# A change to a kernel

A Trainium2 kernel in Tile for eight cores. Each change is traced through the code before it is run; then its result is given, and at the end why.

## The inputs

From the reference program:

~~~python
kernel_name = 'mk_adaln_d1_jaxref_r8_e40fb0'
~~~

The reference program's inputs, by name, type and shape, before any split over the cores:

~~~text
L0_attn_x: bfloat16 [2, 1024, 128]
L0_attn_w_aq: bfloat16 [128, 8, 128]
L0_attn_w_ak: bfloat16 [128, 8, 128]
L0_attn_w_av: bfloat16 [128, 8, 128]
L0_attn_w_ao: bfloat16 [8, 128, 128]
L0_ffn_router: bfloat16 [128, 8]
L0_ffn_experts_gate: bfloat16 [8, 128, 64]
L0_ffn_experts_up: bfloat16 [8, 128, 64]
L0_ffn_experts_down: bfloat16 [8, 64, 128]
L0_ffn_shared_gate: bfloat16 [128, 128]
L0_ffn_shared_up: bfloat16 [128, 128]
L0_ffn_shared_down: bfloat16 [128, 128]
L0_c: bfloat16 [2, 128]
L0_wmod: bfloat16 [128, 768]
~~~

## The kernel

This version passes the check below.

~~~python
from types import SimpleNamespace
import numpy as np
import concourse.bass as bass
from concourse import mybir
BF = mybir.dt.bfloat16
FH = mybir.dt.float16
F32 = mybir.dt.float32
I32 = mybir.dt.int32
ACT = mybir.ActivationFunctionType
ALU = mybir.AluOpType
AX = mybir.AxisListType
RG = [list(range(8))]
LO, HI = 1e-30, 1e30
def input_shard_spec():
    hp = ("core_b", "hbm")
    return {
        "L0_attn_x": ("core_a", None, None),
        "L0_attn_w_aq": (None, hp, None),
        "L0_attn_w_ak": (None, hp, None),
        "L0_attn_w_av": (None, hp, None),
        "L0_attn_w_ao": (hp, None, None),
        "L0_c": ("core_a", None),
    }
def _tables():
    pos = np.arange(1024, dtype=np.float32)
    fr = np.power(np.float32(10000.0), -np.arange(64, dtype=np.float32) / np.float32(64)).astype(np.float32)
    rad = (pos[:, None] * fr[None, :]).astype(np.float32).astype(np.float64)
    cos, sin = np.cos(rad).T, np.sin(rad).T
    cs = np.concatenate([cos, cos], 0).reshape(128, 2, 512)
    sn = np.concatenate([-sin, sin], 0).reshape(128, 2, 512)
    return np.ascontiguousarray(np.stack([cs, sn], 2)).astype(np.float16)
def kernel(tc, ins, outs):
    nc = tc.nc
    V, S, G, T = nc.vector, nc.scalar, nc.gpsimd, nc.tensor
    out = outs[0]
    rope_d = nc.inline_tensor(_tables(), name="rope_tab")
    eye = np.zeros((128, 256), np.float16)
    eye[np.arange(128), np.arange(128)] = 1
    eye[0, 128:192] = 1
    eye[1, 192:256] = 1
    i_d = nc.inline_tensor(eye, name="eye16")
    sel = np.zeros((2, 4, 8, 2, 4, 2, 8, 4, 2), np.float16)
    for i in range(4):
        for b in range(2):
            for u in range(8):
                for t in range(2):
                    sel[b, :, u, t, i, b, u, i, t] = 1
    s_d = nc.inline_tensor(sel.reshape(128, 4, 128), name="sel16")
    with tc.sbuf_pool(name="const", bufs=1) as cp, tc.sbuf_pool(name="work", bufs=3) as wk, \
            tc.psum_pool(name="ps", bufs=1) as pp:
        def big(name):
            return pp.tile([128, 1024], F32, name=name, tag="big", bufs=3)
        def fp(shape, name, dt=F32):
            return pp.tile(shape, dt, name=name, tag="fp", bufs=2)
        x_sb = cp.tile([128, 2, 4, 128], BF, name="x_sb")
        xr = ins["L0_attn_x"][0].rearrange("(c p n) m -> p c n m", p=128, n=4)
        c_sb = cp.tile([128, 1], BF, name="c_sb")
        E = cp.tile([128, 256], FH, name="E")
        sel = cp.tile([128, 4, 128], FH, name="sel")
        wmod = cp.tile([128, 768], BF, name="wmod")
        wqk = cp.tile([128, 2, 2, 128], BF, name="wqk")
        wv = cp.tile([128, 2, 128], BF, name="wv")
        wo = cp.tile([128, 2, 128], BF, name="wo")
        rope = cp.tile([128, 2, 2, 512], FH, name="rope")
        rt = cp.tile([128, 8], BF, name="rt")
        wg = cp.tile([128, 5, 128], BF, name="wg")
        wu = cp.tile([128, 5, 128], BF, name="wu")
        wd = cp.tile([128, 5, 128], BF, name="wd")
        xq = cp.tile([128, 8, 128], BF, name="xq")
        ld = nc.sync.dma_start
        nc.scalar.dma_start(out=c_sb[:], in_=ins["L0_c"].rearrange("o m -> m o"))
        ld(out=x_sb[:, 0], in_=xr[:, 0])
        ld(out=x_sb[:, 1], in_=xr[:, 1])
        nc.scalar.dma_start(out=E[:], in_=i_d[:, :])
        ld(out=wmod[:], in_=ins["L0_wmod"][:, :])
        ld(out=wqk[:, 1], in_=ins["L0_attn_w_ak"][:, :, :])
        ld(out=wqk[:, 0], in_=ins["L0_attn_w_aq"][:, :, :])
        ld(out=rope[:, 0], in_=rope_d[:, 0])
        ld(out=wv[:], in_=ins["L0_attn_w_av"][:, :, :])
        ld(out=wo[:], in_=ins["L0_attn_w_ao"].rearrange("h d m -> d h m"))
        ld(out=rope[:, 1], in_=rope_d[:, 1])
        xb = ins["L0_attn_x"][0].rearrange("(n p) m -> p n m", p=128)
        ld(out=rt[:], in_=ins["L0_ffn_router"][:, :])
        ld(out=wg[:, 0:4].rearrange("p a (e d) -> p (a e) d", e=2),
           in_=ins["L0_ffn_experts_gate"].rearrange("e h d -> h e d"))
        ld(out=wg[:, 4], in_=ins["L0_ffn_shared_gate"][:, :])
        ld(out=wu[:, 0:4].rearrange("p a (e d) -> p (a e) d", e=2),
           in_=ins["L0_ffn_experts_up"].rearrange("e h d -> h e d"))
        ld(out=wu[:, 4], in_=ins["L0_ffn_shared_up"][:, :])
        ld(out=wd[:, 0:4], in_=ins["L0_ffn_experts_down"].rearrange("(a e) d h -> (e d) a h", e=2))
        ld(out=wd[:, 4], in_=ins["L0_ffn_shared_down"][:, :])
        ld(out=sel[:], in_=s_d[:, :, :])
        ld(out=xq[:], in_=xb[:, :])
        ident = E[:, 0:128]
        ind = E[0:2, 128:256]
        identb = cp.tile([128, 128], BF, name="identb")
        G.tensor_copy(out=identb[:], in_=ident)
        identF = cp.tile([128, 128], F32, name="identF")
        zt = cp.tile([128, 512], BF, name="zt")
        G.memset(zt[:], 0.0)
        th = cp.tile([128, 1], F32, name="th")
        hc = cp.tile([128, 1], F32, name="hc")
        sc32 = cp.tile([128, 1], F32, name="sc32")
        sch = cp.tile([128, 1], FH, name="sch")
        schb = cp.tile([128, 128], FH, name="schb")
        sc_all = cp.tile([128, 8, 1], F32, name="sc_all")
        def gather_c():
            with tc.collective(replica_groups=RG, shared_outs=[sc_all[:]], sems=1) as cc:
                (recv,) = cc.sems
                cc.remote_dma_broadcast_einops(sc_all[:], sc32[:], remote_sem=recv, repeat="R p f -> S p R f")
                cc.wait_inc(recv, 16, acquire=[sc_all[:]])
        hT = cp.tile([128, 1024], FH, name="hT")
        sa = cp.tile([128, 1], F32, name="sa")
        ca1 = cp.tile([128, 1], F32, name="ca1")
        gaB = cp.tile([128, 128], F32, name="gaB")
        def clamp_in(ps):
            n = ps.shape[1]
            g = wk.tile([128, n], F32, name=f"cl_g{n}")
            S.activation(g[:], ps, ACT.Copy)
            a = wk.tile([128, n], F32, name=f"cl_a{n}")
            S.activation(a[:], ps, ACT.Abs)
            return g, a
        def clamp_out(dst, g, a):
            G.tensor_scalar(out=a[:], in0=a[:], scalar1=0.25, scalar2=3e38, op0=ALU.max, op1=ALU.min)
            s = wk.tile([128, g.shape[1]], F32, name=f"cl_s{g.shape[1]}")
            G.tensor_scalar(out=s[:], in0=g[:], scalar1=0.0, scalar2=2.0, op0=ALU.is_ge, op1=ALU.mult)
            G.tensor_scalar(out=s[:], in0=s[:], scalar1=1.0, scalar2=-1.0, op0=ALU.mult, op1=ALU.add)
            G.tensor_tensor(out=dst, in0=s[:], in1=a[:], op=ALU.mult)
        mv = [cp.tile([128, 4, 2], F32, name=f"mv{c}") for c in range(2)]
        rstd = [cp.tile([128, 4], F32, name=f"rstd{c}") for c in range(2)]
        def interleave(*seqs):
            seqs = list(seqs)
            while seqs:
                for g in list(seqs):
                    if next(g, seqs) is seqs:
                        seqs.remove(g)
        def stats(c):
            sts = [wk.tile([128, 6], F32, name="st", bufs=8) for _ in range(4)]
            for n in range(4):
                V.bn_stats(out=sts[n][:], in_=x_sb[:, c, n])
                yield
            for n in range(4):
                V.bn_aggr(out=mv[c][:, n], in_=sts[n][:])
        nhalf = cp.tile([128, 4], F32, name="nhalf")
        G.memset(nhalf[:], -0.5)
        eps = cp.tile([128, 1], F32, name="eps")
        G.memset(eps[:], 1e-5)
        tmp = cp.tile([128, 2], F32, name="tmp")
        def use_exp():
            S.activation(tmp[:, 0:1], eps[:], ACT.Exp)
        def use_rsqrt():
            S.activation(tmp[:, 1:2], eps[:], ACT.Abs_reciprocal_sqrt)
        def rsqrt_act(dst, var):
            S.activation(dst, var, ACT.Abs_reciprocal_sqrt, bias=eps[:])
        def rsqrt(dst, var, n):
            v = wk.tile([128, n], F32, name="rs_v")
            G.tensor_scalar(out=v[:], in0=var, scalar1=1.0, scalar2=1e-5, op0=ALU.mult, op1=ALU.add)
            G.tensor_tensor(out=dst, in0=v[:], in1=nhalf[:, 0:n], op=ALU.pow)
        def silu_c():
            V.tensor_scalar(out=hc[:], in0=c_sb[:], scalar1=0.5, scalar2=None, op0=ALU.mult)
            yield
            V.scalar_tensor_tensor(out=sc32[:], in0=th[:], scalar=1.0, in1=hc[:], op0=ALU.add, op1=ALU.mult)
            yield
            V.tensor_copy(out=sch[:], in_=sc32[:])
            V.tensor_copy(out=schb[:], in_=sc32[:, 0:1].to_broadcast([128, 128]))
            yield
        def norm1(c, ns=range(4)):
            hns = []
            for n in ns:
                hn = wk.tile([128, 128], FH, name="hn", bufs=8)
                V.tensor_scalar(out=hn[:], in0=x_sb[:, c, n], scalar1=mv[c][:, n, 0:1], scalar2=rstd[c][:, n:n + 1],
                                op0=ALU.subtract, op1=ALU.mult)
                hns.append(hn)
            return hns
        def trans1(hns):
            pt = fp([128, len(hns), 128], "pt", FH)
            for n, hn in enumerate(hns):
                T.transpose(pt[:, n], hn[:], ident)
            return pt
        def mod1(pt, c, n0=0, k=4, eng=V):
            ht = hT[:, 512 * c:512 * c + 512].rearrange("m (p n) -> m p n", n=4)[:, :, n0:n0 + k]
            src = pt[:].rearrange("m n p -> m p n")
            if eng is V:
                V.tensor_scalar(out=ht, in0=src, scalar1=ca1[:], scalar2=sa[:], op0=ALU.mult, op1=ALU.add)
            else:
                S.activation(ht, src, ACT.Identity, scale=ca1[:], bias=sa[:])
        def warm(n, pw=None):
            pw = fp([128, 512], "pw")[:] if pw is None else pw
            for _ in range(n):
                T.matmul(pw, lhsT=zt[:, 0:128], rhs=zt[:], start=True, stop=True)
        wqks = cp.tile([128, 2, 2, 128], BF, name="wqks")
        def swap_halves():
            for w in (1, 0):
                G.tensor_copy(out=wqks[:, w, :, 0:64], in_=wqk[:, w, :, 64:128])
                G.tensor_copy(out=wqks[:, w, :, 64:128], in_=wqk[:, w, :, 0:64])
        qkT = cp.tile([128, 2, 2, 1024], FH, name="qkT")
        vo = cp.tile([128, 8, 2, 129], BF, name="vo")
        G.memset(vo[:, :, :, 128:129], 1.0)
        def rope_in(c, w, h):
            p = big("pj")
            cs = slice(512 * c, 512 * c + 512)
            T.matmul(p[:, 0:512], lhsT=wqk[:, w, h], rhs=hT[:, cs], start=True, stop=True)
            T.matmul(p[:, 512:1024], lhsT=wqks[:, w, h], rhs=hT[:, cs], start=True, stop=True)
            r1 = wk.tile([128, 2, 512], FH, name="r1")
            S.activation(r1[:].rearrange("p a t -> p (a t)"), p[:], ACT.Copy)
            return SimpleNamespace(w=w, h=h, r1=r1)
        def rope_mul(c, r):
            r.r2 = wk.tile([128, 2, 512], FH, name="r2", bufs=4)
            V.tensor_tensor(out=r.r2[:], in0=r.r1[:], in1=rope[:, c], op=ALU.mult)
        def rope_add(c, r, eng):
            eng.tensor_tensor(out=qkT[:, r.w, r.h, 512 * c:512 * c + 512], in0=r.r2[:, 0], in1=r.r2[:, 1], op=ALU.add)
        def proj(c, items, eng):
            rs = [rope_in(c, w, h) for w, h in items]
            for r in rs:
                rope_mul(c, r)
            for r in rs:
                rope_add(c, r, eng)
        wvo = cp.tile([128, 2, 128], FH, name="wvo")
        wvT = cp.tile([128, 2, 128], BF, name="wvT")
        def vfuse1():
            pvt = fp([128, 2, 128], "pvt", BF)
            for h in range(2):
                T.transpose(pvt[:, h], wv[:, h], identb[:])
            V.tensor_copy(out=wvT[:], in_=pvt[:])
        def vfuse2():
            pwv = fp([128, 2, 128], "pwv")
            for h in range(2):
                T.matmul(pwv[:, h], lhsT=wvT[:, h], rhs=wo[:, h], start=True, stop=True)
            V.tensor_tensor(out=wvo[:], in0=pwv[:], in1=gaB[:].unsqueeze(1).to_broadcast([128, 2, 128]), op=ALU.mult)
        def vproj_in(c):
            pv = big("pv")
            for n in range(4):
                j = 4 * c + n
                T.matmul(pv[:, 256 * n:256 * n + 256], lhsT=hT[:, 128 * j:128 * j + 128], rhs=wvo[:], start=True, stop=True)
            return pv
        def vproj_out(c, pv):
            V.tensor_copy(out=vo[:, 4 * c:4 * c + 4, :, 0:128], in_=pv[:].rearrange("p (n h m) -> p n h m", n=4, h=2))
        where = {}
        def scores(c, items, name, s=None, later=False):
            s = big("s") if s is None else s
            pT = cp.tile([128, 1024], BF, name=name)
            col, cuts = 0, []
            for h, j in items:
                q0 = max(512 * c, 128 * j)
                n = 512 * (c + 1) - q0
                diag = j >= 4 * c
                T.matmul(s[:, col:col + n], lhsT=qkT[:, 1, h, 128 * j:128 * j + 128], rhs=qkT[:, 0, h, q0:q0 + n],
                         start=True, stop=True)
                if diag:
                    cuts.append(col)
                where[(h, j, c)] = (pT, col, q0)
                col += n
            S.activation(pT[:, 0:col], s[:, 0:col], ACT.Exp, scale=1.0 / 128)
            def hide():
                for a in cuts:
                    G.affine_select(out=pT[:, a:a + 128], in_=pT[:, a:a + 128], pattern=[[1, 128]], compare_op=ALU.is_ge,
                                    fill=0.0, base=0, channel_multiplier=-1)
            return hide if later else hide()
        rall = cp.tile([128, 8, 2], F32, name="rall")
        def pv(po, i, js, only=(0, 1)):
            c = i // 4
            for h in only:
                for j in js:
                    pT, col, q0 = where[(h, j, c)]
                    o = col + 128 * i - q0
                    T.matmul(po[:, 129 * h:129 * h + 129], lhsT=pT[:, o:o + 128], rhs=vo[:, j, h],
                             start=(h == 0 and j == 0), stop=(h == 1 and j == i))
        def norm_in(pos, i0, pay, on_act=False):
            k = len(pos)
            for n, po in enumerate(pos):
                V.reciprocal(out=rall[:, i0 + n], in_=po[:, 128:258:129])
            ts = [wk.tile([128, 128], F32, name=f"t{n}") for n in range(k)]
            us = [wk.tile([128, 128], F32, name=f"u{n}") for n in range(k)] if on_act else None
            for n, po in enumerate(pos):
                V.scalar_tensor_tensor(out=ts[n][:], in0=po[:, 0:128], scalar=rall[:, i0 + n, 0:1], in1=xq[:, i0 + n],
                                       op0=ALU.mult, op1=ALU.add)
            for n, po in enumerate(pos if on_act else ()):
                S.activation(us[n][:], po[:, 129:257], ACT.Copy, scale=rall[:, i0 + n, 1:2])
            return pos, i0, pay, ts, us
        def norm_out(nrm, engs=None):
            pos, i0, pay, ts, us = nrm
            for n, po in enumerate(pos):
                dst = pay[:, (i0 + n) % 4]
                if us is None:
                    V.scalar_tensor_tensor(out=dst, in0=po[:, 129:257], scalar=rall[:, i0 + n, 1:2], in1=ts[n][:],
                                           op0=ALU.mult, op1=ALU.add)
                else:
                    engs[n].tensor_tensor(out=dst, in0=us[n][:], in1=ts[n][:], op=ALU.add)
        def norm(pos, i0, pay, engs=None):
            norm_out(norm_in(pos, i0, pay, engs is not None), engs)
        def exchange(pay, name):
            rec = cp.tile([128, 4, 128], FH, name=name)
            with tc.collective(replica_groups=RG, shared_outs=[rec[:]], sems=1) as cc:
                (recv,) = cc.sems
                cc.remote_dma_broadcast_einops(rec[:], pay[:], remote_sem=recv,
                                               rearrange="R (S v) i f -> S (R v) i f")
                cc.wait_inc(recv, 16, acquire=[rec[:]])
            return rec
        sbr = cp.tile([2, 128], FH, name="sbr")
        cbB = cp.tile([128, 128], F32, name="cbB")
        sc2 = cp.tile([128, 2], FH, name="sc2")
        sc2b = cp.tile([128, 2, 64], FH, name="sc2b")
        def mod2s():
            V.tensor_copy(out=sc2[:], in_=sc_all[:, 0:8:4, 0])
            V.tensor_copy(out=sc2b[:], in_=sc_all[:, 0:8:4, 0].unsqueeze(2).to_broadcast([128, 2, 64]))
        def mod2a():
            pm = fp([128, 512], "pm2")
            T.matmul(pm[0:2, 0:128], lhsT=sc2[:], rhs=wmod[:, 384:512], start=True, stop=True)
            T.matmul(pm[:, 128:256], lhsT=sc2b[:], rhs=wmod[:, 512:640], start=True, stop=True)
            T.matmul(pm[:, 256:258], lhsT=wmod[:, 640:768], rhs=sc2[:], start=True, stop=True)
            clamp_out(gT[:, 0], *clamp_in(pm[:, 256:258]))
            V.tensor_copy(out=sbr[:], in_=pm[0:2, 0:128])
            V.tensor_scalar(out=cbB[:], in0=pm[:, 128:256], scalar1=1.0, scalar2=None, op0=ALU.add)
        gT = cp.tile([128, 2, 2], F32, name="gT")
        gTB = cp.tile([128, 2, 2, 64], F32, name="gTB")
        gb2 = cp.tile([128, 2, 128], F32, name="gb2")
        gbB, gbr = gb2[:, 0], gb2[:, 1]
        def mod2b():
            V.reciprocal(out=gT[:, 1], in_=gT[:, 0])
            G.tensor_copy(out=gTB[:], in_=gT[:].unsqueeze(3).to_broadcast([128, 2, 2, 64]))
        def mod2c():
            pg = fp([128, 2, 128], "pgb")
            for k in range(2):
                T.matmul(pg[:, k], lhsT=gTB[:, k].rearrange("p b t -> p (b t)"), rhs=identF[:], start=True, stop=True)
            return pg
        def ffn_ln(rec, f, on_act=False, px=None, copy=False):
            px = fp([128, 128], "px")[:] if px is None else px
            for i in range(4):
                T.matmul(px, lhsT=sel[:, i], rhs=rec[:, i], start=(i == 0), stop=(i == 3))
            if copy:
                xs = wk.tile([128, 128], F32, name="xs")
                S.activation(xs[:], px, ACT.Copy)
                px = xs[:]
                yield
            mvb = wk.tile([128, 2], F32, name="mvb")
            rs2 = wk.tile([128, 1], F32, name="rs2")
            st = wk.tile([128, 6], F32, name="st", bufs=8)
            V.bn_stats(out=st[:], in_=px)
            yield
            V.bn_aggr(out=mvb[:], in_=st[:])
            yield
            f.hc = wk.tile([128, 128], FH, name="hc2")
            V.scalar_tensor_tensor(out=f.hc[:], in0=px, scalar=mvb[:, 0:1], in1=cbB[:], op0=ALU.subtract, op1=ALU.mult)
            yield
            f.x2 = wk.tile([128, 128], FH, name="x2")
            if not on_act:
                rsqrt(rs2[:], mvb[:, 1:2], 1)
            f.mvb = mvb
            f.px = px
            f.rs2 = rs2
        def ffn_d(f):
            f.D = wk.tile([128, 128], FH, name="D")
            V.tensor_scalar(out=f.D[:], in0=ident, scalar1=f.rs2[:], scalar2=None, op0=ALU.mult)
        def ffn_x2(f, eng=V):
            eng.tensor_tensor(out=f.x2[:], in0=f.px, in1=gbr, op=ALU.mult)
        def ffn_h2(f, eng, ph=None):
            ph = fp([128, 128], "ph")[:] if ph is None else ph
            T.matmul(ph, lhsT=sbr[:], rhs=ind, start=True, stop=False)
            T.matmul(ph, lhsT=f.hc[:], rhs=f.D[:], start=False, stop=True)
            f.h2 = wk.tile([128, 128], FH, name="h2")
            if eng is V:
                V.tensor_copy(out=f.h2[:], in_=ph)
            else:
                S.activation(f.h2[:], ph, ACT.Copy)
        def ffn_pl(f, pl=None):
            f.pl = fp([128, 8], "pl")[:] if pl is None else pl
            T.matmul(f.pl, lhsT=f.h2[:], rhs=rt[:], start=True, stop=True)
        def ffn_gu(f):
            f.pg = big("pg") if f.pg is None else f.pg
            for a in range(5):
                T.matmul(f.pg[:, 128 * a:128 * a + 128], lhsT=wg[:, a], rhs=f.h2[:], start=True, stop=True)
            f.pu = big("pu")
            for a in range(5):
                T.matmul(f.pu[:, 128 * a:128 * a + 128], lhsT=wu[:, a], rhs=f.h2[:], start=True, stop=True)
        def ffn_nm(f):
            f.nm = wk.tile([128, 1], F32, name="nm")
            V.tensor_reduce(out=f.nm[:], in_=f.pl, axis=AX.X, op=ALU.max, negate=True)
            f.m8 = wk.tile([128, 8], F32, name="m8")
            V.max(out=f.m8[:], in_=f.pl)
        def ffn_router(f, mid=None):
            if f.m8 is None:
                ffn_nm(f)
            nm, m8 = f.nm, f.m8
            ex = wk.tile([128, 8], F32, name="ex")
            sm = wk.tile([128, 1], F32, name="sm")
            S.activation(ex[:], f.pl, ACT.Exp, bias=nm[:], accum_out=sm[:])
            rs = wk.tile([128, 1], F32, name="rs")
            V.reciprocal(out=rs[:], in_=sm[:])
            em = wk.tile([128, 8], F32, name="em")
            V.scalar_tensor_tensor(out=em[:], in0=f.pl, scalar=m8[:, 1:2], in1=ex[:], op0=ALU.is_ge, op1=ALU.mult)
            f.cfx = wk.tile([128, 8, 64], FH, name="cfx")
            V.tensor_scalar(out=f.cfx[:], in0=em[:].unsqueeze(2).to_broadcast([128, 8, 64]), scalar1=rs[:], scalar2=None,
                            op0=ALU.mult)
        CUT = ((0, 256), (256, 640))
        def ffn_tg(f):
            f.tg = []
            for a, b in CUT:
                t = wk.tile([128, b - a], F32, name=f"tg{a}")
                S.activation(t[:], f.pg[:, a:b], ACT.Tanh, scale=0.5)
                f.tg.append(t)
        def ffn_us(f, eng):
            f.us = wk.tile([128, 640], BF, name="us")
            S.activation(f.us[:], f.pu[:, 0:640], ACT.Copy)
        def ffn_pc(f):
            f.pc = pc = fp([128, 4, 128], "pc")
            for a in range(4):
                T.matmul(pc[:, a], lhsT=f.cfx[:, 2 * a:2 * a + 2], rhs=ident, start=True, stop=True)
        def ffn_g1(f):
            f.g1 = []
            for t, (a, b) in zip(f.tg, CUT):
                g = wk.tile([128, b - a], BF, name=f"g1{a}")
                V.scalar_tensor_tensor(out=g[:], in0=t[:], scalar=1.0, in1=f.pg[:, a:b], op0=ALU.add, op1=ALU.mult)
                f.g1.append(g)
        def ffn_cB(f):
            f.cB = wk.tile([128, 512], BF, name="cB")
            S.activation(f.cB[:], f.pc[:].rearrange("p a t -> p (a t)"), ACT.Copy)
        def ffn_ac1(f, eng):
            f.ac = []
            for g, (a, b) in zip(f.g1, CUT):
                t = wk.tile([128, b - a], BF, name=f"ac{a}")
                eng.tensor_tensor(out=t[:], in0=f.us[:, a:b], in1=g[:], op=ALU.mult)
                f.ac.append(t)
        def ffn_ac2(f, eng, parts=(0, 1)):
            for i in parts:
                t, (a, b) = f.ac[i], CUT[i]
                n = min(b, 512) - a
                eng.tensor_tensor(out=t[:, 0:n], in0=t[:, 0:n], in1=f.cB[:, a:a + n], op=ALU.mult)
        def ffn_pd(f, pd):
            f.pd = pd
            T.matmul(pd, lhsT=ident, rhs=f.x2[:], start=True, stop=False)
            for a in (4, 0, 1, 2, 3):
                t, o = (f.ac[0], 128 * a) if a < 2 else (f.ac[1], 128 * a - 256)
                T.matmul(pd, lhsT=t[:, o:o + 128], rhs=wd[:, a], start=False, stop=(a == 3))
        def ffn_y(f, pool=False):
            y = wk.tile([128, 128], BF, name="y")
            if pool:
                t = wk.tile([128, 128], F32, name="yt")
                S.activation(t[:], f.pd, ACT.Copy)
                G.tensor_tensor(out=y[:], in0=t[:], in1=gbB, op=ALU.mult)
                return y
            V.tensor_tensor(out=y[:], in0=f.pd, in1=gbB, op=ALU.mult)
            return y
        def ffn_rest(f, mid=None, ok=None):
            ffn_tg(f)
            ffn_us(f, S)
            if mid is not None:
                mid()
            ffn_pc(f)
            ffn_g1(f)
            ffn_cB(f)
            pw = fp([128, 512], "pw")
            if ok is not None:
                warm(3, pw[:])
                sum_flag(pw, ok)
            pd = fp([128, 128], "pd")
            ffn_ac1(f, V)
            ffn_ac2(f, V)
            ffn_pd(f, pd[:])
            y = ffn_y(f)
            if ok is not None:
                sum_flag2(pw)
            return y
        def ffn(rec):
            f = SimpleNamespace(pg=None, m8=None)
            interleave(ffn_ln(rec, f))
            ffn_d(f)
            ffn_x2(f)
            ffn_h2(f, V)
            ffn_pl(f)
            ffn_gu(f)
            ffn_router(f)
            return ffn_rest(f)
        def finish(items, between=None):
            parts = [(cp.tile([64, 8, 128], BF, name=f"{nm}{b}"), y[64 * b:64 * b + 64], k, b)
                     for y, k, nm in items for b in range(2)]
            with tc.collective(replica_groups=RG, shared_outs=[p[0][:] for p in parts], sems=len(parts)) as cc:
                for n, (ys, src, _, _) in enumerate(parts):
                    cc.remote_dma_broadcast_einops(ys[:], src, remote_sem=cc.sems[n], repeat="R (u a) m -> S (R u) a m",
                                                   sizes={"u": 8})
                for n, (ys, _, _, _) in enumerate(parts):
                    cc.wait_inc(cc.sems[n], 16, acquire=[ys[:]])
            for n, (ys, _, k, b) in enumerate(parts):
                nc.sync.dma_start(
                    out=out[b, 512 * k:512 * k + 512].rearrange("(i q t) m -> q i (t m)", q=64, t=2),
                    in_=ys[:].rearrange("q (i t) m -> q i (t m)", t=2))
            if between is not None:
                between()
        def check_range():
            g1 = wk.tile([128, 16], F32, name="ok1")
            rv = rall[:].rearrange("p i h -> p (i h)")
            V.tensor_scalar(out=g1[:], in0=rv, scalar1=LO, scalar2=None, op0=ALU.is_gt)
            g2 = wk.tile([128, 16], F32, name="ok2")
            cnt = cp.tile([128, 1], F32, name="cnt")
            call = cp.tile([128, 8, 1], F32, name="call")
            def upper():
                V.scalar_tensor_tensor(out=g2[:], in0=rv, scalar=HI, in1=g1[:], op0=ALU.is_lt, op1=ALU.mult)
            def rest():
                V.tensor_reduce(out=cnt[:], in_=g2[:], axis=AX.X, op=ALU.add)
                with tc.collective(replica_groups=RG, shared_outs=[call[:]], sems=1) as cc:
                    (recv,) = cc.sems
                    cc.remote_dma_broadcast_einops(call[:], cnt[:], remote_sem=recv, repeat="R p f -> S p R f")
                    cc.wait_inc(recv, 16, acquire=[call[:]])
                return call
            return upper, rest
        ones = cp.tile([128, 1], F32, name="ones")
        G.memset(ones[:], 1.0)
        bad = cp.tile([1, 1], I32, name="bad")
        def sum_flag(pt, call):
            T.matmul(pt[0:1, 0:8], lhsT=ones[:], rhs=call[:, :, 0], start=True, stop=True)
        def sum_flag2(pt):
            tot = wk.tile([1, 1], F32, name="tot")
            V.tensor_reduce(out=tot[:], in_=pt[0:1, 0:8], axis=AX.X, op=ALU.add)
            V.tensor_scalar(out=bad[:], in0=tot[:], scalar1=-1.0, scalar2=16384.0, op0=ALU.mult, op1=ALU.add)
        def load_flag():
            return nc.values_load(bad[0:1, 0:1], min_val=0, max_val=16384)
        def slow_block(i, maskb, pay):
            nk = 128 * (i + 1)
            po = big("po")
            for h in range(2):
                s = big("s")
                for c0 in range(0, nk, 512):
                    c1 = min(nk, c0 + 512)
                    last = c1 == nk
                    T.matmul(s[:, c0:c1], lhsT=qkT[:, 0, h, nk - 128:nk], rhs=qkT[:, 1, h, c0:c1], start=True, stop=not last)
                    if last:
                        T.matmul(s[:, nk - 128:nk], lhsT=identb[:], rhs=maskb[:], start=False, stop=True)
                nm = wk.tile([128, 1], F32, name="nm")
                V.tensor_reduce(out=nm[:], in_=s[:, 0:nk], axis=AX.X, op=ALU.max, negate=True)
                nms = wk.tile([128, 1], F32, name="nms")
                V.tensor_scalar(out=nms[:], in0=nm[:], scalar1=1.0 / 128, scalar2=None, op0=ALU.mult)
                p = wk.tile([128, 1024], BF, name="p_s")
                S.activation(p[:, 0:nk], s[:, 0:nk], ACT.Exp, bias=nms[:], scale=1.0 / 128)
                pt = fp([128, 8, 128], "ptp", BF)
                for j in range(i + 1):
                    T.transpose(pt[:, j], p[:, 128 * j:128 * j + 128], identb[:])
                pT = wk.tile([128, 8, 128], BF, name="pT_s")
                V.tensor_copy(out=pT[:, 0:i + 1], in_=pt[:, 0:i + 1])
                for j in range(i + 1):
                    T.matmul(po[:, 129 * h:129 * h + 129], lhsT=pT[:, j], rhs=vo[:, j, h], start=(j == 0), stop=(j == i))
            norm([po], i, pay)
        def slow():
            maskb = cp.tile([128, 128], BF, name="maskb")
            G.memset(maskb[:], 0.0)
            G.affine_select(out=maskb[:], in_=maskb[:], pattern=[[-1, 128]], compare_op=ALU.is_ge, fill=-1.28e32,
                            base=0, channel_multiplier=1)
            for k in range(2):
                pay = cp.tile([128, 4, 128], FH, name=f"payS{k}")
                for i in range(4):
                    slow_block(4 * k + i, maskb, pay)
                finish([(ffn(exchange(pay, f"recS{k}")), k, f"yallS{k}")])
        payA = cp.tile([128, 4, 128], FH, name="payA")
        payB = cp.tile([128, 4, 128], FH, name="payB")
        ET = mybir.EngineType
        with tc.manual_schedule(engines={ET.PE, ET.Activation, ET.DVE, ET.Pool}):
            pw = fp([128, 512], "pw")
            warm(7, pw[:])
            S.activation(th[:], c_sb[:], ACT.Tanh, scale=0.5)
            interleave(stats(0), silu_c())
            pm = big("pm")
            for j in range(2):
                T.matmul(pm[:, j:j + 1], lhsT=wmod[:, 128 * j:128 * j + 128], rhs=sch[:], start=True, stop=True)
            T.matmul(pm[:, 128:256], lhsT=schb[:], rhs=wmod[:, 256:384], start=True, stop=True)
            use_rsqrt()
            rsqrt_act(rstd[0][:], mv[0][:, :, 1])
            use_exp()
            swap_halves()
            gather_c()
            G.tensor_copy(out=identF[:], in_=ident)
            s1 = stats(1)
            next(s1)
            next(s1)
            next(s1)
            hn0 = norm1(0)
            V.tensor_copy(out=sa[:], in_=pm[:, 0:1])
            V.tensor_scalar(out=ca1[:], in0=pm[:, 1:2], scalar1=1.0, scalar2=None, op0=ALU.add)
            warm(2, pw[:])
            pt0 = trans1(hn0[0:2])
            mod1(pt0, 0, 0, 2)
            pt1 = trans1(hn0[2:4])
            mod1(pt1, 0, 2, 2, S)
            interleave(s1)
            rsqrt(rstd[1][:], mv[1][:, :, 1], 4)
            cga = clamp_in(pm[:, 128:256])
            vfuse1()
            r0k = rope_in(0, 1, 0)
            rope_mul(0, r0k)
            rope_add(0, r0k, G)
            h1 = norm1(1, (0, 1))
            clamp_out(gaB[:], *cga)
            r0q = rope_in(0, 0, 0)
            rope_mul(0, r0q)
            h1 += norm1(1, (2,))
            rope_add(0, r0q, V)
            h1 += norm1(1, (3,))
            r2k = rope_in(0, 1, 1)
            r2q = rope_in(0, 0, 1)
            warm(3)
            pt = trans1(h1[0:2])
            mod1(pt, 1, 0, 2)
            pt = trans1(h1[2:4])
            mod1(pt, 1, 2, 2, S)
            rope_mul(0, r2k)
            rope_mul(0, r2q)
            rope_add(0, r2k, G)
            G.tensor_scalar(out=xq[:, 0:4], in0=xq[:, 0:4], scalar1=0.25, scalar2=0.0, op0=ALU.mult, op1=ALU.add)
            rope_add(0, r2q, V)
            mod2s()
            cutA0 = scores(0, [(0, 0), (0, 1), (0, 3)], "pA0", later=True)
            rq0 = rope_in(1, 0, 0)
            vfuse2()
            rope_mul(1, rq0)
            rope_add(1, rq0, V)
            mod2a()
            mod2b()
            cutA0()
            scores(0, [(1, 0), (1, 1), (1, 3)], "pA1")
            scores(0, [(0, 2), (1, 2)], "pA2")
            rq1 = rope_in(1, 0, 1)
            vproj_out(0, vproj_in(0))
            rope_mul(1, rq1)
            rope_add(1, rq1, V)
            pgb = mod2c()
            S.activation(gb2[:], pgb[:], ACT.Copy)
            scores(1, [(0, 0), (0, 1)], "pB00")
            scores(1, [(0, 2), (0, 3)], "pB01")
            def pv_pair():
                po = big("po")
                return [po[:, 512 * n:512 * n + 258] for n in range(2)]
            def pv_fp(i):
                return [fp([128, 258], f"po{n}")[:] for n in range(2)]
            pos = pv_fp(0)
            for n in range(2):
                pv(pos[n], n, range(n + 1))
            norm(pos, 0, payA)
            rk0 = rope_in(1, 1, 0)
            scores(1, [(1, 0), (1, 1)], "pB10")
            rk1 = rope_in(1, 1, 1)
            rope_mul(1, rk0)
            rope_add(1, rk0, G)
            pos = pv_fp(2)
            for n in range(2):
                pv(pos[n], 2 + n, range(3 + n))
            scores(1, [(1, 2), (1, 3)], "pB11")
            norm(pos, 2, payA)
            G.tensor_scalar(out=xq[:, 4:8], in0=xq[:, 4:8], scalar1=0.25, scalar2=0.0, op0=ALU.mult, op1=ALU.add)
            G.tensor_scalar(out=wd[:].rearrange("p a m -> p (a m)"), in0=wd[:].rearrange("p a m -> p (a m)"), scalar1=0.5,
                            scalar2=0.0, op0=ALU.mult, op1=ALU.add)
            recA = exchange(payA, "recA")
            pvB = vproj_in(1)
            fA = SimpleNamespace(pg=None, m8=None)
            pxA = fp([128, 128], "px")
            scores(1, [(0, 4), (0, 5), (0, 7)], "pB02")
            p6 = fp([128, 258], "po6")[:]
            pv(p6, 6, range(4), (0,))
            pv(p6, 6, range(4), (1,))
            rope_mul(1, rk1)
            rope_add(1, rk1, V)
            vproj_out(1, pvB)
            cut12 = scores(1, [(1, 4), (1, 5), (1, 7)], "pB12", later=True)
            lnA = ffn_ln(recA, fA, px=pxA[:])
            interleave(lnA)
            ffn_x2(fA)
            cut12()
            sB3 = big("s")
            pos = pv_pair()
            for n in range(2):
                pv(pos[n], 4 + n, range(4), (0,))
            scores(1, [(0, 6), (1, 6)], "pB3", sB3)
            for n in range(2):
                pv(pos[n], 4 + n, range(4), (1,))
            p7 = fp([128, 258], "po7")[:]
            pv(p7, 7, range(6), (0,))
            pv(p6, 6, range(4, 6), (0,))
            pv(p7, 7, range(4), (1,))
            fA.pg = big("pg")
            fa = big("fa")
            ffn_d(fA)
            ffn_h2(fA, S, fa[:, 0:128])
            for n in range(2):
                pv(pos[n], 4 + n, range(4, 5 + n))
            nrm = norm_in(pos, 4, payB, True)
            pv(p6, 6, range(4, 6), (1,))
            ffn_pl(fA, fa[:, 128:136])
            pv(p6, 6, range(6, 7))
            pv(p7, 7, range(7, 8), (0,))
            pv(p7, 7, range(4, 6), (1,))
            pv(p7, 7, range(6, 7))
            pv(p7, 7, range(7, 8), (1,))
            norm_out(nrm, (G, G))
            n6 = norm_in([p6, p7], 6, payB)
            ffn_nm(fA)
            norm_out(n6)
            recB = exchange(payB, "recB")
            ffn_gu(fA)
            ffn_tg(fA)
            ffn_router(fA)
            ffn_us(fA, S)
            use_rsqrt()
            ffn_g1(fA)
            ffn_ac1(fA, G)
            warm(3)
            fB = SimpleNamespace(pg=None, m8=None)
            lnB = ffn_ln(recB, fB, True)
            next(lnB)
            pdA = big("pdA")
            wp = pdA[:, 512:1024]
            ffn_pc(fA)
            next(lnB)
            next(lnB)
            interleave(lnB)
            ok_hi, ok = check_range()
            rsqrt_act(fB.rs2[:], fB.mvb[:, 1:2])
            fA.cB = fA.pc[:].rearrange("p a t -> p (a t)")
            use_exp()
            warm(3, wp)
            ffn_d(fB)
            ffn_x2(fB)
            ok_hi()
            ffn_h2(fB, V, pdA[:, 128:256])
            ok = ok()
            ffn_ac2(fA, V, (0,))
            ffn_pl(fB)
            ffn_gu(fB)
            ffn_nm(fB)
            ffn_ac2(fA, V, (1,))
            ffn_pd(fA, pdA[:, 0:128])
            ffn_router(fB)
            ya = []
            yB = ffn_rest(fB, lambda: ya.append(ffn_y(fA, True)), ok)
            yA = ya[0]
        with tc.manual_schedule(engines={ET.SP, ET.Activation}):
            flag = []
            finish([(yA, 0, "yallA"), (yB, 1, "yallB")], lambda: flag.append(load_flag()))
            flag = flag[0]
        with tc.If(flag > 0):
            slow()
~~~

## The check

Each version is built for the chip and then run in the instruction-level simulator with its race detector on. The run must end, and the outputs must be finite and agree with the reference within bounds. A version can fail by a data race, a semaphore race, a deadlock, NaN or inf, wrong values, a read of memory that it has not written, or a refusal by the build. The simulator fills memory that was never written with NaN and refuses most reads of bytes that still belong to an earlier tile. Tile gives a tile its slot at its first write; tiles of one tag take their slots in the order in which the code first writes them, while other ready work may be reordered; a deadlock over slots is found when the kernel is built.

## Change 1, to the kernel above

~~~diff
--- before.py
+++ after.py
@@ -388,9 +388,8 @@
             V.reciprocal(out=rs[:], in_=sm[:])
             em = wk.tile([128, 8], F32, name="em")
             V.scalar_tensor_tensor(out=em[:], in0=f.pl, scalar=m8[:, 1:2], in1=ex[:], op0=ALU.is_ge, op1=ALU.mult)
-            f.cfx = wk.tile([128, 8, 64], FH, name="cfx")
-            V.tensor_scalar(out=f.cfx[:], in0=em[:].unsqueeze(2).to_broadcast([128, 8, 64]), scalar1=rs[:], scalar2=None,
-                            op0=ALU.mult)
+            f.cfx = wk.tile([128, 8], FH, name="cfx")
+            V.tensor_scalar(out=f.cfx[:], in0=em[:], scalar1=rs[:], scalar2=None, op0=ALU.mult)
         CUT = ((0, 256), (256, 640))
         def ffn_tg(f):
             f.tg = []
@@ -404,7 +403,7 @@
         def ffn_pc(f):
             f.pc = pc = fp([128, 4, 128], "pc")
             for a in range(4):
-                T.matmul(pc[:, a], lhsT=f.cfx[:, 2 * a:2 * a + 2], rhs=ident, start=True, stop=True)
+                T.matmul(pc[:, a], lhsT=f.cfx[:, 2 * a:2 * a + 2].unsqueeze(2).to_broadcast([128, 2, 64]), rhs=ident, start=True, stop=True)
         def ffn_g1(f):
             f.g1 = []
             for t, (a, b) in zip(f.tg, CUT):
~~~

### Trace

1. The diff, hunk by hunk.
 - Hunk 1, `ffn_router`: tile `cfx` (pool `wk`, tag `cfx`, 3 slots) shrinks from `[128, 8, 64]` FH to `[128, 8]` FH; the DVE `tensor_scalar` now reads `em[:]` directly and writes 8 elements per partition.
 - Hunk 2, `ffn_pc`: the stationary operand of four matmuls becomes `f.cfx[:, 2a:2a+2].unsqueeze(2).to_broadcast([128, 2, 64])`, a view with a step of 0 on its last dim. The output `pc` (tag `fp`, one bank) and `rhs=ident` stay.

2. The values in `cfx`. Before, element (e, d) was `em[:, e] * rs` rounded to fp16, for d in 0..63. Now element e is `em[:, e] * rs` rounded to fp16 once. `em` is `[128, 8]` F32, `rs` is `[128, 1]` F32 as a pointer scalar, and the output is FH, as before. Shapes of input and output agree at `[128, 8]`. The DVE instruction is legal: one SBUF input, a pointer scalar from partition 0, an SBUF output. The value is the same bit for bit.

3. Shape of the stationary view. For a=0, `f.cfx[:, 0:2]` is `[128, 2]`; `unsqueeze(2)` gives `[128, 2, 1]`; `to_broadcast([128, 2, 64])` gives steps [row, 1, 0], counts [128, 2, 64]. For a=1 the columns are 2:4; for a=3 they are 6:8, the last two of eight. All lie inside the tile. M is 2 × 64 = 128, so output `pc[:, a]` is `[128, 128]`, and K is 128 on both operands. The earlier operand was also three-dimensional, `[128, 2, 64]` with steps [row, 64, 1], so the rank presented to the matmul is unchanged.

4. Does column order survive? Column m of the old stationary operand was expert 2a + m // 64. In the new view, m = 64·e + d reads element 2a + e. Thus m=0 and m=63 read expert 2a, while m=64 and m=127 read expert 2a+1. The product `lhsT.T @ ident` places coefficient (2a + m // 64, token t) at `pc[m, a, t]`, which is the same as before.

5. Is a step of 0 legal on a stationary operand? The Trainium skill's SBUF page describes an operand as a start address with `step_elem`/`num_elem` pairs, whose later dims are element steps along the partition, copied by codegen as written. A step of 0 fits that field, and the partition dim still steps exactly one row. The start is 4a bytes from the tile start, a multiple of 2, so alignment holds.

6. Fast weight load: the TensorE page says it engages automatically with 128 weights and a non-fp32 dtype, and bounds the column step to -1,023 through 1,024 elements. Here the innermost step is 0, inside that range. With four chunks of 32 columns, chunks 0 and 1 fall in expert 2a, chunks 2 and 3 in 2a+1; a chunk step formed as -(32·step) would be 0 on the inner dim. How the loader forms chunks over two dims is not given by the page; the old operand was contiguous across them (64 × 1 then step 64), the new one is not. The check runs an instruction-level simulator that reads the access pattern, so this leaves a residual doubt about the build only.

7. Dependencies. `ffn_router(fA)` writes `cfx` on DVE; `ffn_pc(fA)` later reads it on PE in the code order. Tile tracks both through the tile, and the broadcast view still names the same tile, elements 2a and 2a+1. For B, `ffn_router(fB)` precedes `ffn_rest`, which calls `ffn_pc(f)`. In `slow()`, `ffn` calls `ffn_router` before `ffn_rest`. Every element read was written by the single `tensor_scalar`, so no unwritten byte is reached.

8. Slots and other readers. `cfx` appears in `ffn_router` and `ffn_pc` only. The tag keeps three slots, each smaller than the former 1024 bytes per partition, so space does not grow. A shares the tag with B and with the slow path, all the same shape. The first-write order is untouched: no tile is added or removed. PSUM `pc` is four 512-byte ranges in one 2 KiB bank, with `start=True` on each; nothing accumulates, so clearing bits harms none.

9. Weighing. The riskiest new access is the stationary read with step 0. It closes on shape and order by `to_broadcast([128, 2, 64])` matching column m to expert 2a + m // 64. What remains is a builder refusal of a zero-step weight pattern, which no printed rule states. The forecast is a pass with the same values.

Verdict before the run: it passes the check (chance of passing: 83 in 100).

### Result

The version was refused by the build.

~~~text
AssertionError: matmul: the stationary operand (lhsT) lowers to [[8, 128], [1, 2], [0, 64]], which must be a [K, M] pattern with exactly one free dimension (got 3 dims including the partition dim); slice or rearrange lhsT so its free dims merge (the compiler back end: "RHS AP can only have one free dimension")
~~~

## Trying a fix

The build refuses the stationary operand in `ffn_pc`. In the message `[8, 128]` is the partition dim of the 8-element `cfx` row, `[1, 2]` the two experts of `2 * a:2 * a + 2`, and `[0, 64]` the broadcast. Before the change the free dims were [64, 2] and [1, 64], and 64 elements of step 1 end where the next expert starts, so they merged into one run of 128. Steps 1 and 0 cannot merge, so the change's new `lhsT` line sets off the refusal. A repair must give each stationary operand one free dim and still put expert 2a in rows 0 to 63 of `pc[:, a]` and 2a+1 in rows 64 to 127. One matmul per expert does so and keeps the small `cfx`; widening the tile again would undo the change.

~~~diff
--- before.py
+++ after.py
@@ -404,5 +404,7 @@
             f.pc = pc = fp([128, 4, 128], "pc")
             for a in range(4):
-                T.matmul(pc[:, a], lhsT=f.cfx[:, 2 * a:2 * a + 2].unsqueeze(2).to_broadcast([128, 2, 64]), rhs=ident, start=True, stop=True)
+                for e in range(2):
+                    T.matmul(pc[64 * e:64 * e + 64, a], lhsT=f.cfx[:, 2 * a + e:2 * a + e + 1].to_broadcast([128, 64]),
+                             rhs=ident, start=True, stop=True)
         def ffn_g1(f):
             f.g1 = []
~~~

Each `lhsT` should lower to [[8, 128], [0, 64]], one free dim. Eight matmuls of 64 columns fill all 128 rows of the four ranges of `pc`, in the old expert order. Each `start=True` clears bits only in its own two quadrants, and nothing accumulates. No tile or byte is added. The new risks are a refusal of step 0 in a stationary operand and the column tile at output partition 64; both look legal, so a pass is likely. Chance of passing: 82 in 100.

The patched version passed the check.

The run confirms that a one-free-dim `lhsT` with step 0 is accepted and that outputs starting at partition 64 give right values; the patched version was not run on a chip. The patch cures the fault for the check and adds no order that data did not need. `cfx` stays at 8 elements per partition; the change's single matmul per `a` is given up, eight now standing for four. No other printed operand needs mending.

## Why change 1 failed

The rule comes from the message: a stationary operand must lower to exactly one free dimension. Two free dims of count above 1 merge only when the outer step equals the inner step times the inner count; the new view has 1 against 0 × 64. Before the change, the fully written `cfx` protected the line, since its step of 64 between experts equalled 1 × 64.

On a chip. The build refuses this version, so no program exists and nothing reaches a chip.

The trace in hindsight. Step 3 went wrong: "so the rank presented to the matmul is unchanged". It wrote down the steps of both views, but compared only how many dims were written and never tested whether they merge. Its own numbers were enough for that test.

Step 5 asked whether a step of 0 is legal, which was not the obstacle, as the patched version's run shows, and took the general operand encoding as enough for a stationary operand. Step 6 came closest, noting that the old operand was contiguous and the new one is not, yet read it as a question of how the weight loader forms its chunks and left only a residual doubt about the build. Step 9 kept that doubt but tied it to "a zero-step weight pattern", not to the count of free dims. The column order in step 4 and the single writer of `cfx` in step 7 hold.

To carry over. When a matmul's stationary operand, outside DoubleRow, is given a new view, a broadcast or any other, write its step and count pairs and check that the free dims merge into one: between dims of count above 1, where the steps are not 0, the outer step must equal the inner step times the inner count. A step of 0 under a non-zero outer step does not merge when both counts are above 1; a step of 0 as the only free dim is accepted by this check.
